# A change to a kernel

A Trainium2 kernel in raw Bass. Each change is traced through the code before it is run; then its result is given, and at the end why.

## The inputs

From the reference program:

~~~python
kernel_name = 'mk_flamingo_gated_d2_seqx_r8_8b44d5'
~~~

The reference program's inputs, by name, type and shape:

~~~text
x: float32 [8, 128, 256]
ctx_2048: float32 [8, 128, 256]
g_xattn: float32 [2]
g_ffn: float32 [2]
L0_xattn_ssm_kernel: float32 [16, 256]
L0_xattn_D: float32 [16]
L0_ffn_gate_w: float32 [32, 256]
L0_ffn_w_gate_up: float32 [32, 256, 352]
L0_ffn_w_down: float32 [32, 176, 256]
L0_ffn_ws_gate_up: float32 [256, 704]
L0_ffn_ws_down: float32 [352, 256]
L1_xattn_encoding: float32 [2, 1, 1, 256, 8]
L1_xattn_Wq: float32 [128, 128]
L1_xattn_bq: float32 [128]
L1_xattn_Wk: float32 [128, 128]
L1_xattn_bk: float32 [128]
L1_xattn_Wv: float32 [128, 128]
L1_xattn_bv: float32 [128]
L1_xattn_Wm: float32 [128, 128]
L1_xattn_bm: float32 [128]
L1_ffn_router_w: float32 [256, 8]
L1_ffn_Wa: float32 [8, 256, 128]
L1_ffn_Wb: float32 [8, 128, 256]
~~~

## The kernel

This version passes the check below. Parts that the changes do not touch are left out, as marked.

~~~python
from contextlib import ExitStack
import concourse.bass as bass
from concourse import mybir
F32 = mybir.dt.float32
BF16 = mybir.dt.bfloat16
I32 = mybir.dt.int32
U16 = mybir.dt.uint16
ALU = mybir.AluOpType
ACT = mybir.ActivationFunctionType
AX = mybir.AxisListType.X
B, S, L = 8, 128, 256
P = 128
LB = L // P
T = B * S
NH, HD = 16, 8
# ... lines 16 to 21 left out
MC, TC = 32, CAP - 32
# ... lines 23 to 28 left out
E1, TOPK1 = 8, 2
# ... lines 30 to 32 left out
UN = NH // 2
LEAD = 12
def build(nc, x, ctx_in, g_xattn, g_ffn, ssm, dskip, gate_w, wgu, wdn, wsgu, wsdn, enc,
          wq, bq, wk, bk, wv, bv, wm, bm, rw, wa, wb, out):
    es = ExitStack()
    with es:
        def sb(name, shape, dt=F32):
            return es.enter_context(nc.sbuf_tensor(name, shape, dt))
        def sem(name):
            return es.enter_context(nc.semaphore(name))
        kpad_d = nc.dram_tensor("kpad_d", [NH, P + L], F32, kind="Internal")
        rows_d = nc.dram_tensor("rows_d", [T + 1, RW0], F32, kind="Internal")
        kparts_d = nc.dram_tensor("kparts_d", [3, P, T * 2], BF16, kind="Internal")
        qparts_d = nc.dram_tensor("qparts_d", [5, P, T * 2], BF16, kind="Internal")
        X = sb("X", [P, B, L])
        XN = sb("XN", [P, B, L])
        CTX = sb("CTX", [P, B, L])
        XNT = CTX[:, :, :].rearrange("p b l -> p (b l)").rearrange("p (k t) -> p k t", k=LB)
        R1 = sb("R1", [P, 8192])
# ... lines 52 to 56 left out
        SA = sb("SA", [P, 3, T])
        WG = sb("WG", [P, 2 * NW, LB, 2 * INTER])
        WD = sb("WD", [P, 2 * NW, 2, L])
        IDF = sb("IDF", [P, P])
        IDB = sb("IDB", [P, P], BF16)
# ... lines 62 to 65 left out
        PWT = sb("PWT", [P, 2, P])
        BST = R1[0:6, 512:640]
# ... lines 68 to 71 left out
        RW = sb("RW", [P, LB, E1])
# ... lines 73 to 76 left out
        RS = sb("RS", [P, B])
# ... lines 78 to 88 left out
        PS = es.enter_context(nc.psum_tensor("PS", [P, 8, 512], F32))
        def r2(a, n, pat=None, **kw):
            v = R2[:, a:a + n]
            return v.rearrange(pat, **kw) if pat else v
# ... lines 93 to 102 left out
        KR = rope_views(SA[:, :, :].rearrange("p s n -> p (s n)")[:, 0:1024 + 768])
        EB = SA[:, 2, 0:512].rearrange("p (k f c) -> p k f c", k=LB, f=2)
        OH = r2(7632, 768 * B).bitcast(BF16).rearrange("p (b c e) -> p b c e", b=B, c=CAP)
        SGT = r2(3536, 3072, "p (u n) -> p u n", u=6)
        THS2 = r2(6608, 1024, "p (u n) -> p u n", u=2)
        THSX = XN[:, :, :].rearrange("p b l -> p (b l)").rearrange("p (u n) -> p u n", u=4)
        def tile_at(k):
            return 7632 + 896 * k if k < 7 else 3152 + 896 * (k - 7)
        def oht(k):
            return r2(tile_at(k), 512).bitcast(BF16)
        def yparts(k):
            return r2(tile_at(k) + 512, 384).bitcast(BF16).rearrange("p (s n) -> p s n", s=3)
        IOTE = R1[:, 7296:8064].bitcast(BF16).rearrange("p (c e) -> p c e", c=CAP)
        IOTT = r2(14208, 512).bitcast(U16)
        XG = r2(14720, 4 * RW0, "p (s n) -> p s n", s=4)
# ... lines 118 to 124 stand in the diff
        SPARE = [R1[:, i * (WGPAIR + WDPAIR):(i + 1) * (WGPAIR + WDPAIR)] for i in range(3)]
        def upw(n):
            p = n % NPAIR
            if p < NW:
                return WG[:, 2 * p:2 * p + 2, :, :]
            flat = (SPARE[p - NW][:, 0:WGPAIR] if p < 2 * NW else
                    SHW[:, :, :].rearrange("p k f -> p (k f)") if p == 2 * NW else CTXF[:, 0:WGPAIR])
# ... lines 132 to 140 left out
        def small(n):
            a = base[0]
            base[0] += n
            return r2(a, n)
# ... lines 145 to 147 left out
        C2 = small(512).rearrange("p (b g k) -> p b g k", b=B, g=NG)
        RK = small(64).rearrange("p (b g) -> p b g", b=B)
        SC = small(256).rearrange("p (b e) -> p b e", b=B)
        M8 = small(64).rearrange("p (b k) -> p b k", b=B)
        SS = small(256).rearrange("p (b e) -> p b e", b=B)
        EX = small(256).rearrange("p (b e) -> p b e", b=B)
# ... lines 154 to 159 stand in the diff
        SEL = small(256).rearrange("p (b e) -> p b e", b=B)
        VL = small(256)
        PKB = sb("PKB", [P, B, E0], BF16)
# ... lines 163 to 173 left out
        YR = sb("YR", [P, L])
# ... lines 175 to 180 left out
        KST = stacks(R1[:, 0:4096], (r2(8192, 2048), r2(0, 2048)))
        QST = stacks(R1[:, 4096:8192], (r2(10240, 2048), SAF[:, 0:2048]))
        QR = rope_views(WD[:, :, :, :].rearrange("p s f n -> p (s f n)"))
        PX = r2(2048, 4096, "p (s h m n) -> p s h m n", s=4, h=2, m=LB)
# ... lines 185 to 188 left out
        RO = r2(6336, 32, "p (m h) -> p m h", m=LB)
        ON = r2(6400, 256, "p (m d h) -> p m d h", m=LB, d=HD)
        OT = r2(6656, 256)
        TMP = r2(6912, 256)
        SQ = r2(7168, 256)
        OTS = r2(12288, 2048, "p (s q n) -> p s q n", s=2, q=NH // 4)
        V32 = r2(14336, 2048, "p (s m h c) -> p s m h c", s=2, m=LB, h=NH)
# ... lines 196 to 208 stand in the diff
        EQ4 = small4(64).rearrange("p (b e) -> p b e", b=B)
        PF4 = small4(64).rearrange("p (b e) -> p b e", b=B)
        EX4 = small4(64).rearrange("p (b e) -> p b e", b=B)
        C4 = small4(8)
        S4 = small4(8)
        RM4 = sb("RM4", [P, B, E1])
        CP = sb("CP", [P, B, 3, E1], BF16)
        CPT = sb("CPT", [3 * E1, T], BF16)
        SELE = sb("SELE", [3 * E1, E1, P], BF16)
        ld_ctx, ld_x, ld_ssm, ld_w, ld_enc, ld_g, ld_sh = (sem(n) for n in (
            "ld_ctx", "ld_x", "ld_ssm", "ld_w", "ld_enc", "ld_g", "ld_sh"))
        ld_up = [sem(f"ld_up{i}") for i in range(NPAIR)]
        ld_down = [sem(f"ld_down{i}") for i in range(NPAIR)]
        kpad_out, ld_tt, const_ok, kpad_ok = (sem(n) for n in ("kpad_out", "ld_tt", "const_ok", "kpad_ok"))
        cr_ok = sem("cr_ok")
        dve_step, act_step, pool_step = sem("dve_step"), sem("act_step"), sem("pool_step")
        job_pe, job_act = sem("job_pe"), sem("job_act")
        kv_ready, conv_done, z_done, ol_done = sem("kv_ready"), sem("conv_done"), sem("z_done"), sem("ol_done")
        kp_pe, kp_free, kp_parts, kp_out = sem("kp_pe"), sem("kp_free"), sem("kp_parts"), sem("kp_out")
        cast_in, cast_out, k_sum, k_rest = sem("cast_in"), sem("cast_out"), sem("k_sum"), sem("k_rest")
        enc_ok, f_ok = sem("enc_ok"), sem("f_ok")
        ln_var, ln_pow, ln_ok = sem("ln_var"), sem("ln_pow"), sem("ln_ok")
        ot_pe, ot_x = sem("ot_pe"), sem("ot_x")
        rows_out, zrow_out = sem("rows_out"), sem("zrow_out")
        xt_pe, xt_act = sem("xt_pe"), sem("xt_act")
        lg_pe, ss_ok, ex_ok, selb_ok, pos_pe = (sem(n) for n in ("lg_pe", "ss_ok", "ex_ok", "selb_ok", "pos_pe"))
        sh_pe, sh_th, sh_act, sh_bank = sem("sh_pe"), sem("sh_th"), sem("sh_act"), sem("sh_bank")
        oh_ok, oht_ok, ix_pe, ix_ok = (sem(n) for n in ("oh_ok", "oht_ok", "ix_pe", "ix_ok"))
        xg_in = [sem(f"xg_in{i}") for i in range(4)]
        xb_pe, xb_act, gu_pe, th_ok, at_ok, y_pe, y_ok = (sem(n) for n in (
            "xb_pe", "xb_act", "gu_pe", "th_ok", "at_ok", "y_pe", "y_ok"))
        as_ok, at_pe = sem("as_ok"), sem("at_pe")
        vl_ok, exn_ok, wts_out, ws_ok = sem("vl_ok"), sem("exn_ok"), sem("wts_out"), sem("ws_ok")
        ixs_ok, ixt_pe, pad_ok = sem("ixs_ok"), sem("ixt_pe"), sem("pad_ok")
        mo_pe, mo_x = sem("mo_pe"), sem("mo_x")
        qp_pe, qp_free, qp_parts = sem("qp_pe"), sem("qp_free"), sem("qp_parts")
        qp_out = [sem(f"qp_out{c}") for c in range(B // 2)]
        st_in = [sem(f"st_in{s}") for s in range(NPLACE)]
        s_pe, s_max, ms_ok, mt_pe, mr_ok = (sem(n) for n in ("s_pe", "s_max", "ms_ok", "mt_pe", "mr_ok"))
        mrow_in, st_pe, p_ok, pv_pe = (sem(n) for n in ("mrow_in", "st_pe", "p_ok", "pv_pe"))
        on_ok, ont_pe, ot_ok, wm_pe, x3_ok = (sem(n) for n in ("on_ok", "ont_pe", "ot_ok", "wm_pe", "x3_ok"))
# ... lines 250 to 255 stand in the diff
        HB = B // 2
        LN2, LN3, LN4 = 2, 2 + B // 2, 2 + B
        QC = B // 2
        RISE = 4
        EARLY = LEAD - RISE // 2
        NMAX = B * NH // 2
        QBANK = (6, 4, 0)
# ... lines 263 to 268 stand in the diff
        def column(k):
            g, t = divmod(k, 3)
            return 3 * g + 2 if t == 2 else 3 * (2 * (g % 2) + t) + g // 2
        block = es.enter_context(nc.Block())
        @block.sync
        def _(sp):
            sp.dma_start(KPAD[:, P:P + L], ssm).then_inc(ld_ssm, 16)
            sp.dma_start(DSK[:, :], dskip.rearrange("(h a) -> h a", a=1)).then_inc(ld_ssm, 16)
            sp.dma_start(CTX[:, :, :], ctx_in.rearrange("b s l -> s b l")).then_inc(ld_ctx, 16)
            sp.dma_start(X[:, :, :], x.rearrange("b s l -> s b l")).then_inc(ld_x, 16)
# ... lines 279 to 281 left out
            tap = bass.AP(tensor=kpad_d, offset=1, ap=[[1, P], [P + L, NH], [1, L]])
# ... lines 283 to 309 left out
            sp.dma_start(rows_d.ap()[1:T + 1, L:RW0].rearrange("(b s) e -> s b e", b=B), EX).then_inc(wts_out, 16)
            sp.wait_ge(sh_pe, 6)
# ... lines 312 to 324 left out
            sp.dma_start(WA, wa.rearrange("e (k p) r -> p e k r", p=P)).then_inc(ld_ab, 16)
            sp.dma_start(WB, wb.rearrange("e p n -> p e n")).then_inc(ld_ab, 16)
            def stack(b, which):
                for r in range(3):
                    rows = slice(3 * HD * r, 3 * HD * r + 3 * HD)
                    dst, src, part = (KST, kparts_d, 0) if which == "k" else (QST, qparts_d, r)
# ... lines 331 to 348 left out
            sp.wait_ge(kp_out, 16 * QC)
# ... lines 350 to 358 left out
            sp.wait_ge(mo_pe, QC)
# ... lines 360 to 367 left out
            for b in range(B):
                if b + 1 < B:
                    maxrow(b + 1)
                if b + NPLACE < B:
                    sp.wait_ge(st_pe, NH * (b + 1))
                    stack(b + NPLACE, "k")
                    sp.wait_ge(qp_out[(b + NPLACE) // 2], 32)
# ... lines 375 to 385 stand in the diff
            n = [0]
            def done(ins):
                n[0] += 1
                ins.then_inc(pool_step, 1)
                pool.wait_ge(pool_step, n[0])
            done(pool.memset(IDF[:, :], 0.0))
            done(pool.affine_select(out=IDF[:, :], in_=IDF[:, :], compare_op=ALU.not_equal, fill=1.0,
                                    base=0, pattern=[[-1, P]], channel_multiplier=1))
            pool.tensor_copy(IDB[:, :], IDF[:, :]).then_inc(const_ok, 1)
            pool.memset(MH[:, :], -0.5).then_inc(const_ok, 1)
            rk = [0]
            def root(a, z):
# ... lines 398 to 400 left out
                r, v, t = RSB[:, a:z], RSA[:, a:z], RS[:, a:z]
# ... lines 402 to 405 left out
                pool.tensor_tensor(t, t, r, ALU.mult).then_inc(ln_pow, 1)
                pool.wait_ge(ln_pow, rk[0])
            root(0, HB)
            root(HB, B)
            def kpart(c, s):
# ... lines 411 to 413 left out
                dst = KR["a"] if s == 0 else KR["parts"][:, 2, :]
# ... lines 415 to 462 left out
            done(pool.memset(SELE[:, :, :], 0.0))
            for s in range(3):
                done(pool.affine_select(out=SELE[:, :, :], in_=SELE[:, :, :], compare_op=ALU.not_equal,
                                        fill=1.0, base=-s * E1, pattern=[[-1, E1], [0, P]],
                                        channel_multiplier=1))
            for c in range(QC):
                root(2 * c, 2 * c + 2)
            pool.wait_ge(job_act, 12)
            pool.iota(IOTE, [[1, CAP], [0, E0]], base=0, channel_multiplier=0,
                      allow_small_or_imprecise_dtypes=True).then_inc(const_ok, 1)
# ... lines 473 to 478 stand in the diff
            pool.wait_ge(zrow_out, 16)
            for k in range(KT0):
                if k >= 4:
                    pool.wait_ge(xb_pe, k - 3)
                    pool.wait_ge(ws_ok, k - 3)
# ... lines 484 to 494 stand in the diff
                for m in range(LB):
                    ins = pool.tensor_copy(V32[:, b % 2, m, :, 0:HD + 1], V9[:, m, b, :, :])
# ... lines 497 to 506 left out
            for b in range(B):
                pool.wait_ge(tmp_ok, b + 1)
                pool.tensor_tensor(X[:, b, :], X[:, b, :], TMP, ALU.add).then_inc(x3_ok, 1)
# ... lines 510 to 516 stand in the diff
        def _(act):
            act.dma_start(GR[:, 0:2], g_xattn.partition_broadcast(P)).then_inc(ld_g, 16)
# ... lines 519 to 525 left out
            act.dma_start(RW[:, :, :], rw.rearrange("(k p) e -> p k e", p=P)).then_inc(ld_w, 16)
            jn = [0]
            def job(dst, src):
                act.wait_ge(job_pe, jn[0] + 1)
                act.activation(dst, src, ACT.Copy).then_inc(job_act, 1)
                jn[0] += 1
            def bank(i, w=512):
                return PS[:, i, 0:w]
            def cast(parts, a, c, s, q):
# ... lines 535 to 540 left out
                act.activation(parts[:, s, :], a, ACT.Copy).then_inc(cast_out, 1)
            for g in range(4):
                job(KT[:, 4 * g:4 * g + 4, :].rearrange("p k c -> p (k c)"), bank(g % 2))
            half = "(a t s) -> a t s"
            for i, v in enumerate((bk, bq)):
                act.dma_start(BST[2 * i:2 * i + 1, :], v.rearrange("(a n) -> a n", a=1)).then_inc(ld_w, 16)
                src = v.rearrange(half, t=2, s=NH)
                dst = BST[2 * i + 1:2 * i + 2, :].rearrange("p (a t s) -> p a t s", t=2, s=NH)
# ... lines 549 to 563 left out
            for i, w in enumerate((0, 2)):
                src = WT[:, w, :].rearrange("p (a t s) -> p a t s", t=2, s=NH)
                dst = PWT[:, i, :].rearrange("p (a t s) -> p a t s", t=2, s=NH)
                for t in range(2):
                    act.activation(dst[:, :, t, :], src[:, :, 1 - t, :], ACT.Copy).then_inc(f_ok, 1)
# ... lines 569 to 571 left out
            for c in range(QC):
                act.wait_ge(xt_pe, c + 1)
                act.activation(XNT[:, :, c * 256:c * 256 + 256], bank(6 + c % 2).rearrange("p (k n) -> p k n", k=LB),
                               ACT.Copy).then_inc(xt_act, 1)
            def shared(u):
                act.wait_ge(sh_pe, u + 1)
                if u == 0:
                    act.wait_ge(kp_out, 16 * QC)
# ... lines 580 to 586 left out
                act.activation(SA[0:m, f, n2 * 512:n2 * 512 + 512], PS[0:m, b0 + 1, :], ACT.Copy).then_inc(sh_bank, 1)
                act.wait_ge(act_step, u + 2)
                act.activation(ths(u)[0:m, :], ths(u)[0:m, :], ACT.Copy, bias=1.0).then_inc(sh_th, 1)
            shared(0)
            act.wait_ge(ss_ok, 1)
            act.activation(EX, SS, ACT.Exp).then_inc(ex_ok, 1)
            for u in range(1, 4):
                shared(u)
            def xbcopy(k):
# ... lines 596 to 599 left out
                if t < 2:
                    act.activation(XB[:, t, :, :], PS[:, 7, 0:256], ACT.Copy).then_inc(xb_act, 1)
                    return
                act.wait_ge(pad_ok, 1)
                src = PS[:, 7, 0:256].rearrange("p (q v c) -> p q v c", v=2, c=TC)
                for v in range(2):
                    dst = XBZ[:, v, :, :].rearrange("p k (j w c) -> p (k j) w c", w=2, c=TC)
# ... lines 607 to 613 left out
            def atcopy(k):
# ... lines 615 to 622 left out
                act.wait_ge(pad_ok, 2)
                src = PS[0:HI, 6, 0:256].rearrange("p (q v c) -> p q v c", v=2, c=TC)
                for v in range(2):
                    dst = ATZ[:, v, :, :].rearrange("p f (j w c) -> p (f j) w c", w=2, c=TC)
# ... lines 627 to 641 left out
            def exps(H):
# ... lines 643 to 646 left out
                act.activation(PX[:, G % 4, H % 2].rearrange("p m n -> p (m n)"), PS[:, H % 2, :], ACT.Exp,
                               scale=sc).then_inc(p_ok, 1)
            def heads4(Q):
                b, q = divmod(Q, NH // 4)
# ... lines 651 to 653 left out
                act.activation(OTS[:, b % 2, q, :], PS[:, 6, 0:L], ACT.Copy).then_inc(ots_ok, 1)
            def turned(b):
# ... lines 656 to 658 left out
                act.activation(OT, PS[:, 7, 0:L], ACT.Copy).then_inc(ot_ok, 1)
            def gated(b):
                act.wait_ge(wm_pe, b + 1)
                if b >= 1:
                    act.wait_ge(x3_ok, b)
                act.activation(TMP, PS[:, 7, L:2 * L], ACT.Identity, bias=BMG[:, 0:1], scale=TGT[:, 1:2])\
# ... lines 665 to 675 stand in the diff
                    exps(2 * (b * UN + g) + 1)
                    if b == 0 and g in (5, 7):
                        cast(QR["parts"], QR["a"], QC - 1, (g - 5) // 2, True)
                    if g % 2 == 1 and b * UN + g >= 3:
                        heads4((b * UN + g) // 2 - 1)
                    if b >= 1 and g == 5:
                        turned(b - 1)
                    if b >= 1 and g == 6:
# ... lines 684 to 714 stand in the diff
            jn = [0]
            def job(parts):
# ... lines 717 to 723 left out
            def turn(src, off, idn=IDF, m=P):
# ... lines 725 to 727 left out
            for g in range(4):
                lb, b0 = divmod(4 * g, B)
                job([turn(CR[:, b0 + i, lb, :], i * P) for i in range(4)])
            for g in (0, 2, 1, 3):
                lb, b0 = divmod(4 * g, B)
                pe.wait_ge(ln_ok, 1 + b0 // HB)
# ... lines 734 to 788 left out
            pe.wait_ge(kp_free, QC)
            pe.wait_ge(job_act, NJ)
            for c in range(QC):
                pe.wait_ge(ln_ok, LN2 + c + 1)
                if c >= 2:
                    pe.wait_ge(xt_act, c - 1)
# ... lines 795 to 799 left out
                if c >= 1:
                    pe.wait_ge(xt_act, c)
                    logits0(c - 1)
            pe.wait_ge(xt_act, QC)
            logits0(QC - 1).then_inc(lg_pe, 1)
            pe.wait_ge(ld_sh, 48)
            pe.wait_ge(ot_x, 4)
            def shared(u):
# ... lines 808 to 816 left out
                last.then_inc(sh_pe, 1)
# ... lines 818 to 829 left out
            for b in range(B):
                pe.wait_ge(oh_ok, b + 1)
# ... lines 832 to 905 left out
            def combine(k, b):
                for s in range(3):
                    last = pe.matmul(place(b), oht(k)[:, b * P:b * P + P], yparts(k)[:, s, :], start=False, stop=True,
                                     skip_group_check=True)
# ... lines 910 to 948 left out
            def smax(M):
# ... lines 950 to 952 left out
                if M == 1:
                    pe.wait_ge(mo_x, QC)
                if g == 0:
                    pe.wait_ge(st_in[b % NPLACE], 16 * 6 * (b // NPLACE + 1) + 16)
                if M >= 2:
                    pe.wait_ge(s_max, M - 1)
# ... lines 959 to 966 left out
            def maxturn(b):
# ... lines 968 to 970 left out
                elif b == 1:
                    pe.wait_ge(qp_free, QC + 1)
# ... lines 973 to 987 left out
            while early:
                smax(early.pop(0))
                if early and early[0] == 2:
                    pe.wait_ge(ln_ok, LN3 + QC - 1)
# ... lines 992 to 994 left out
            def scores(H):
# ... lines 996 to 998 left out
                if H == 0:
                    pe.wait_ge(qp_free, QC - 1)
                if H >= 2:
                    pe.wait_ge(p_ok, H - 1)
# ... lines 1003 to 1009 left out
            def values(Q, m):
                b, q = divmod(Q, NH // 4)
                if m == 0:
                    pe.wait_ge(p_ok, 4 * Q + 4)
# ... lines 1014 to 1017 left out
                for j in range(4):
                    last = pe.matmul(PS[32 * j:32 * j + 32, 6, 0:L], V32[:, b % 2, m, 4 * q + j, :],
# ... lines 1020 to 1022 left out
            def back(b, n):
                pe.wait_ge(ots_ok, (NH // 4) * (b + 1))
                if n == 1:
# ... lines 1026 to 1031 stand in the diff
                    pe.wait_ge(mr_ok, 2)
                for q in range(NH // 4):
                    last = pe.transpose(PS[:, 7, q * P:q * P + P], OTS[:, b % 2, q, n * P:n * P + P], IDF[:, :])
                last.then_inc(on_pe, 1)
            def outturn(b):
                pe.wait_ge(on_ok, 2 * b + 2)
                if b + 2 < B:
                    pe.wait_ge(mr_ok, b + 3)
                for n in range(LB):
                    last = pe.transpose(PS[:, 7, n * P:n * P + P], ON[:, n].rearrange("p d h -> p (d h)"), IDF[:, :])
                last.then_inc(ont_pe, 1)
            def project(b):
                pe.wait_ge(ot_ok, b + 1)
                for j in range(4):
                    last = pe.matmul(PS[32 * j:32 * j + 32, 7, 256:512], WT[:, 3, 32 * j:32 * j + 32], OT, start=True, stop=True)
                last.then_inc(wm_pe, 1)
            def xturn(b):
# ... lines 1049 to 1055 stand in the diff
                if i == 0:
                    pe.wait_ge(ln_ok, LN4)
                    pe.wait_ge(mr_ok, 1)
                else:
                    pe.wait_ge(qp_free, QC)
# ... lines 1061 to 1066 stand in the diff
                    scores(2 * G)
                    if q:
                        smax(q.pop(0))
# ... lines 1070 to 1072 left out
                    if G < RISE // 2:
                        smax(q.pop(0))
                    if b == 0 and g in (2, 3):
                        qlast(g - 2)
                    if g == NH - LEAD and b + 1 < B:
# ... lines 1078 to 1083 stand in the diff
                        if g == 3:
                            back(b - 1, 1)
                        if g == 5:
# ... lines 1087 to 1158 stand in the diff
            n = [0]
            def done(ins):
                n[0] += 1
                ins.then_inc(dve_step, 1)
                dve.wait_ge(dve_step, n[0])
            def bc(v, shape, axis):
                return v.unsqueeze(axis).to_broadcast(shape)
            lk = [0]
            def stats(bs):
                for b in bs:
                    ins = dve.bn_stats(STT[:, b, :], X[:, b, :])
                done(ins)
                for b in bs:
                    ins = dve.bn_aggr(MV[:, b, :], STT[:, b, :])
                done(ins)
                dve.tensor_scalar(RSA[:, bs[0]:bs[-1] + 1], MV[:, bs[0]:bs[-1] + 1, 1], EPS, None, ALU.add)\
                    .then_inc(ln_var, 1)
            def apply(bs):
                lk[0] += 1
                dve.wait_ge(ln_pow, lk[0])
                for b in bs:
                    ins = dve.tensor_scalar(XN[:, b, :], X[:, b, :], MV[:, b, 0:1], RS[:, b:b + 1],
                                            ALU.subtract, ALU.mult)
                ins.then_inc(ln_ok, 1)
# ... lines 1183 to 1201 left out
            def rope(c, R, bias, sem_pe, sem_free, sem_parts, cast0, b0):
# ... lines 1203 to 1212 left out
                def add_up():
                    dve.wait_ge(sem_free, c + 1)
                    dve.tensor_tensor(R["a"], R["a"], R["b"], ALU.add)\
                        .then_inc(cast_in if cast0 >= QC else k_sum, 1)
# ... lines 1217 to 1266 left out
            dve.wait_ge(lg_pe, 1)
# ... lines 1268 to 1284 left out
            dve.tensor_tensor(SS, SC, bc(M8[:, :, 0], sh3, 2), ALU.subtract).then_inc(ss_ok, 1)
# ... lines 1286 to 1300 left out
            dve.tensor_tensor(EX, EX, bc(SE, sh3, 2), ALU.mult).then_inc(exn_ok, 1)
# ... lines 1302 to 1309 left out
            for b in range(B):
                dve.tensor_tensor(OH[:, b, 0:CAP, :], bc(PKB[:, b, :], [P, CAP, E0], 1), IOTE, ALU.is_equal)\
                    .then_inc(oh_ok, 1)
# ... lines 1313 to 1326 left out
            def shared(u):
                n2, f = divmod(u, 3)
                m = SHF[f][1]
                dst = SA[0:m, f, n2 * 512:n2 * 512 + 512]
                dve.wait_ge(sh_th, u + 1)
                done(dve.tensor_tensor(SGT[0:m, u, :], SGT[0:m, u, :], ths(u)[0:m, :], ALU.mult))
                dve.tensor_tensor(dst, dst, SGT[0:m, u, :], ALU.mult).then_inc(sh_act, 1)
# ... lines 1334 to 1377 left out
            def rowmax(M):
                dve.wait_ge(s_pe, M + 1)
                bk = 4 - 2 * (M % 2)
                dve.tensor_reduce(MX[:, 2 * (M % UN):2 * (M % UN) + 2, :].rearrange("p h m -> p (h m)"),
                                  PS[:, bk:bk + 2, :].rearrange("p a n -> p (a n)")
                                  .rearrange("p (m n) -> p m n", n=L), AX, ALU.max).then_inc(s_max, 1)
            def maxparts(b):
                dve.wait_ge(s_max, UN * (b + 1))
                if b >= 1:
                    dve.wait_ge(ms_ok, b)
                if b >= 1:
                    dve.wait_ge(mt_pe, b)
                m = MX[:, :, :].rearrange("p h m -> p (h m)")
                done(dve.tensor_scalar(MS[:, 0, :], m, -1.0, None, ALU.mult))
                done(dve.scalar_tensor_tensor(out=MXR[:, :], in0=m, scalar=-1.0, in1=MS[:, 0, :], op0=ALU.mult,
                                              op1=ALU.subtract))
                done(dve.tensor_copy(MS[:, 1, :], MXR[:, :]))
                dve.tensor_tensor(MS[:, 2, :], MXR[:, :], MS[:, 1, :], ALU.subtract).then_inc(ms_ok, 1)
            def maxcopy(b):
                dve.wait_ge(mt_pe, b + 1)
                if b >= 1:
                    dve.wait_ge(mrow_in, 48 * b)
                dve.tensor_copy(MR[0:96, :], PS[0:96, 7, 0:64].bitcast(BF16)).then_inc(mr_ok, 1)
# ... lines 1401 to 1410 left out
            for g in range(1, QC - 1):
                steps = qrope(g - 1)
# ... lines 1413 to 1418 left out
            steps = qrope(QC - 2)
# ... lines 1420 to 1428 left out
            def normal(b, m):
                dve.wait_ge(on_pe, 2 * b + m + 1)
                if b >= 1 and m == 0:
                    dve.wait_ge(ont_pe, b)
                o = PS[:, 7, :].rearrange("p (h c) -> p h c", h=NH)
                done(dve.reciprocal(RO[:, m, :], o[:, :, HD]))
                dve.tensor_tensor(ON[:, m], o[:, :, 0:HD].rearrange("p h d -> p d h"),
                                  bc(RO[:, m, :], [P, HD, NH], 1), ALU.mult).then_inc(on_ok, 1)
            q = list(range(EARLY, NMAX))
            def asknorm(c):
                dve.wait_ge(nq_ok, HB * (c + 1))
                dve.tensor_scalar(RSA[:, c * HB:c * HB + HB], NQ[:, c * HB:c * HB + HB], 1e-24, None, ALU.max)\
                    .then_inc(ln_var, 1)
            last2 = range(B - 2, B)
            def qlast(i):
                dve.wait_ge(qp_pe, QC + i)
                if i == 0:
                    dve.wait_ge(qp_parts, QC - 1)
                dve.scalar_tensor_tensor(out=two(QR["b" if i else "a"]), in0=two(PS[:, 7, :]),
                                         scalar=BT[:, 2 + i:3 + i], in1=bc(FQ[:, i, :], [P, 2, L], 1),
                                         op0=ALU.add, op1=ALU.mult).then_inc(qp_free, 1)
            def qlastsum():
                dve.wait_ge(qp_free, QC + 1)
# ... lines 1452 to 1492 stand in the diff
                    dve.tensor_tensor(eq, lg, bc(m8[:, :, TOPK1 - 1], s8, 2), ALU.is_equal)
                    done(dve.tensor_tensor(gt, lg, bc(m8[:, :, TOPK1 - 1], s8, 2), ALU.is_gt))
                    dve.tensor_tensor(lg, lg, bc(m8[:, :, 0], s8, 2), ALU.subtract).then_inc(ss4_ok, 1)
                def second():
                    done(dve.tensor_reduce(c4, gt, AX, ALU.add))
                    done(dve.tensor_scalar(c4, c4, -1.0, float(TOPK1), ALU.mult, ALU.add))
                    done(dve.tensor_tensor_scan(pf.rearrange(fl), rm.rearrange(fl), eq.rearrange(fl), 0.0,
                                                ALU.mult, ALU.add))
                    done(dve.tensor_tensor(pf, pf, bc(c4, s8, 2), ALU.is_le))
                    done(dve.tensor_tensor(eq, eq, pf, ALU.mult))
                    done(dve.tensor_tensor(gt, gt, eq, ALU.add))
                def third():
                    dve.wait_ge(ex4_ok, c + 1)
                    done(dve.tensor_tensor(ex, ex, gt, ALU.mult))
                    done(dve.tensor_reduce(s4, ex, AX, ALU.add))
                    done(dve.reciprocal(s4, s4))
                    done(dve.tensor_tensor(ex, ex, bc(s4, s8, 2), ALU.mult))
                    done(dve.tensor_copy(cp[:, :, 0, :], ex))
                    done(dve.tensor_tensor(ex, ex, cp[:, :, 0, :], ALU.subtract))
# ... lines 1512 to 1544 stand in the diff
                    for g in range(2):
                        v = X[:, 4 * c + 2 * g:4 * c + 2 * g + 2, :].rearrange("p b l -> p (b l)")
                        dve.scalar_tensor_tensor(out=v, in0=PS[:, 2 * c + g, :], scalar=TGT[:, 3:4], in1=v,
                                                 op0=ALU.mult, op1=ALU.add).then_inc(o_ok, 1)
# ... lines 1549 to 1570 left out
~~~

## The check

Each version is built for the chip and then run in the instruction-level simulator with its race detector on. The run must end, and the outputs must be finite and agree with the reference within bounds. A version can fail by a data race, a semaphore race, a deadlock, NaN or inf, wrong values, a read of memory that it has not written, or a refusal by the build. The simulator fills memory that was never written with NaN and refuses most reads of bytes that still belong to an earlier tile.

## Change 1, to the kernel above

~~~diff
--- before.py
+++ after.py
@@ -118,7 +118,6 @@
         XB = r2(15872, 512, "p (s k n) -> p s k n", s=2, k=LB)
         CTXF = CTX[:, :, :].rearrange("p b l -> p (b l)")
         XNF = XN[:, :, :].rearrange("p b l -> p (b l)")
-        XBZ = CTXF[:, 1408:1920].rearrange("p (v k n) -> p v k n", v=2, k=LB)
         ATZ = R1[0:HI, 7296:7808].rearrange("p (v f n) -> p v f n", v=2, f=2)
         WGPAIR = 2 * LB * 2 * INTER
         WDPAIR = 2 * 2 * L
@@ -154,6 +153,7 @@
         GTR = small(256).rearrange("p (b e) -> p b e", b=B)
         EQ = small(256).rearrange("p (b e) -> p b e", b=B)
         PF = small(256).rearrange("p (b e) -> p b e", b=B)
+        XBZ = C2[:, :, :, :].rearrange("p b g k -> p (b g k)").rearrange("p (v k n) -> p v k n", v=2, k=LB)
         IXS = C1[0:96, :, :, :].rearrange("p b g k -> p (b g k)")
         CNT = small(8)
         SE = small(8)
@@ -196,13 +196,13 @@
         WGF = WG[:, :, :, :].rearrange("p s k f -> p (s k f)")
         WA = WGF[:, 0:2048].rearrange("p (e k r) -> p e k r", e=E1, k=LB)
         WB = WGF[:, 2048:4096].rearrange("p (e n) -> p e n", e=E1)
-        CB = r2(12288, 1024, "p (s n) -> p s n", s=2)
-        AE = r2(13312, 1024, "p (s n) -> p s n", s=2)
-        b4 = [14592]
+        CB = R1[:, 0:1024].rearrange("p (s n) -> p s n", s=2)
+        AE = R1[:, 1024:2048].rearrange("p (s n) -> p s n", s=2)
+        b4 = [2048]
         def small4(n):
             a = b4[0]
             b4[0] += n
-            return r2(a, n)
+            return R1[:, a:a + n]
         LG4 = small4(64).rearrange("p (b e) -> p b e", b=B)
         M84 = small4(64).rearrange("p (b e) -> p b e", b=B)
         GT4 = small4(64).rearrange("p (b e) -> p b e", b=B)
@@ -250,6 +250,7 @@
         ots_ok, on_pe, tmp_ok, v32_ok, nq_ok, bmg_ok = (sem(n) for n in (
             "ots_ok", "on_pe", "tmp_ok", "v32_ok", "nq_ok", "bmg_ok"))
         ld_ab, c_ok, ct_pe, ct_ok = (sem(n) for n in ("ld_ab", "c_ok", "ct_pe", "ct_ok"))
+        lgr_ok = sem("lgr_ok")
         ss4_ok, ex4_ok = sem("ss4_ok"), sem("ex4_ok")
         cb_pe, cb_ok, a_pe, ae_ok, o_pe, o_ok, out_dma = (sem(n) for n in (
             "cb_pe", "cb_ok", "a_pe", "ae_ok", "o_pe", "o_ok", "out_dma"))
@@ -263,6 +264,10 @@
         SHB = (4, 2, 4, 2, 2, 2)
         SHFREE = (0, 0, 1, 2, 4, 5)
         NJ = 16
+        def logit_bank(c):
+            return PS[:, 6 if c else 7, 256:256 + HB * E1]
+        def weight_bank(u):
+            return (2 if u < E1 else 6) + u % 2
         def experts(k):
             g, t = divmod(k, 3)
             return [8 * g + 4 * t + j for j in range(4)]
@@ -375,11 +380,11 @@
                     stack(b + NPLACE, "q")
                 if b == 0:
                     qout(QC - 1)
-            for c in range(2):
-                sp.wait_ge(o_ok, 2 * c + 2)
-                sp.dma_start(out.rearrange("b s l -> s b l")[:, 4 * c:4 * c + 4, :], X[:, 4 * c:4 * c + 4, :])\
+            for g in range(QC):
+                sp.wait_ge(o_ok, g + 1)
+                sp.dma_start(out.rearrange("b s l -> s b l")[:, 2 * g:2 * g + 2, :], X[:, 2 * g:2 * g + 2, :])\
                   .then_inc(out_dma, 16)
-            sp.wait_ge(out_dma, 32)
+            sp.wait_ge(out_dma, 16 * QC)
             sp.wait_ge(zrow_out, 16)
         @block.gpsimd
         def _(pool):
@@ -473,6 +478,10 @@
             pool.wait_ge(ot_pe, 4)
             pool.iota(IOTT, [[1, T]], base=1, channel_multiplier=0,
                       allow_small_or_imprecise_dtypes=True).then_inc(const_ok, 1)
+            pool.wait_ge(ss_ok, 1)
+            pool.memset(XBZ, 0.0).then_inc(pad_ok, 1)
+            pool.wait_ge(oh_ok, B)
+            pool.memset(ATZ, 0.0).then_inc(pad_ok, 1)
             pool.wait_ge(ix_ok, 1)
             pool.wait_ge(rows_out, 16)
             pool.wait_ge(wts_out, 16)
@@ -484,11 +493,6 @@
                 pool.indirect_dma_start(XG[:, k % 4, :], None, rows_d.ap(),
                                         bass.IndirectOffsetOnAxis(ap=IX[:, column(k):column(k) + 1], axis=0))\
                     .then_inc(xg_in[k % 4], 16)
-                if k == 2:
-                    pool.wait_ge(sh_pe, 6)
-                    pool.memset(XBZ, 0.0).then_inc(pad_ok, 1)
-                    pool.wait_ge(oh_ok, B)
-                    pool.memset(ATZ, 0.0).then_inc(pad_ok, 1)
             def padded(b):
                 if b >= 2:
                     pool.wait_ge(pv_pe, (NH // 4) * (b - 1))
@@ -510,7 +514,7 @@
                 if b + 2 < B:
                     padded(b + 2)
                 root(b, b + 1)
-                if b == B - 3:
+                if b == B - 4:
                     root(0, HB)
             root(HB, B)
         @block.scalar
@@ -665,11 +669,24 @@
                     .then_inc(tmp_ok, 1)
             def xturned(b):
                 act.wait_ge(xt_pe, 4 + b + 1)
-                act.activation(XNT[:, :, b * P:b * P + P], PS[:, 3 if b == B - 1 else 7, 0:L].rearrange("p (k t) -> p k t", k=LB), ACT.Copy)\
+                act.activation(XNT[:, :, b * P:b * P + P], PS[:, 6 if b == B - 1 else 7, 0:L].rearrange("p (k t) -> p k t", k=LB), ACT.Copy)\
                     .then_inc(xt_act, 1)
                 if b >= 1:
                     act.wait_ge(nq_ok, b)
                 act.activation(SQ, XN[:, b, :], ACT.Square, accum_out=NQ[:, b:b + 1]).then_inc(nq_ok, 1)
+            def ex4(c):
+                act.wait_ge(ss4_ok, c + 1)
+                act.activation(EX4[:, c * HB:c * HB + HB, :], LG4[:, c * HB:c * HB + HB, :], ACT.Exp)\
+                    .then_inc(ex4_ok, 1)
+            def ctturned(c):
+                act.wait_ge(ct_pe, c + 1)
+                act.activation(CPT[:, c * 512:c * 512 + 512], PS[0:24, 7 if c else 3, :].bitcast(BF16)[:, c * 512:c * 512 + 512],
+                               ACT.Copy).then_inc(ct_ok, 1)
+            def weightcopy(u):
+                act.wait_ge(cb_pe, u + 1)
+                if u >= 2:
+                    act.wait_ge(ae_ok, u - 1)
+                act.activation(CB[:, u % 2, :], bank(weight_bank(u)), ACT.Copy).then_inc(cb_ok, 1)
             for b in range(B):
                 for g in range(UN):
                     exps(2 * (b * UN + g))
@@ -684,31 +701,27 @@
                         gated(b - 1)
                     if b >= 2 and g == 7:
                         xturned(b - 2)
-            def ex4(c):
-                act.wait_ge(ss4_ok, c + 1)
-                act.activation(EX4[:, c * HB:c * HB + HB, :], LG4[:, c * HB:c * HB + HB, :], ACT.Exp)\
-                    .then_inc(ex4_ok, 1)
-            def ctturned(c):
-                act.wait_ge(ct_pe, c + 1)
-                act.activation(CPT[:, c * 512:c * 512 + 512], PS[0:24, 3, :].bitcast(BF16)[:, c * 512:c * 512 + 512],
-                               ACT.Copy).then_inc(ct_ok, 1)
+                    if b == B - 2 and g == 4:
+                        ex4(0)
+                    if b == B - 2 and g == 7:
+                        ctturned(0)
+                    if b == B - 1 and g in (2, 4):
+                        weightcopy((g - 2) // 2)
             heads4(B * NH // 4 - 1)
-            ex4(0)
+            weightcopy(2)
+            weightcopy(3)
             turned(B - 1)
+            weightcopy(4)
             gated(B - 1)
-            ctturned(0)
             xturned(B - 2)
-            for u in range(2 * E1):
-                act.wait_ge(cb_pe, u + 1)
-                if u >= 2:
-                    act.wait_ge(ae_ok, u - 1)
-                act.activation(CB[:, u % 2, :], bank(6 + u % 2), ACT.Copy).then_inc(cb_ok, 1)
-                if u == 2:
-                    xturned(B - 1)
-                if u == 3:
-                    ex4(1)
-                if u == 6:
-                    ctturned(1)
+            weightcopy(5)
+            weightcopy(6)
+            xturned(B - 1)
+            weightcopy(7)
+            ex4(1)
+            ctturned(1)
+            for u in range(E1, 2 * E1):
+                weightcopy(u)
         @block.tensor
         def _(pe):
             pe.wait_ge(const_ok, 1)
@@ -1026,6 +1039,8 @@
                     pe.wait_ge(on_ok, 2 * b + 1)
                 elif b >= 2:
                     pe.wait_ge(xt_act, 4 + b - 1)
+                    if b == B - 3:
+                        pe.wait_ge(lgr_ok, 1)
                 elif b == 1:
                     pe.wait_ge(tmp_ok, 1)
                 else:
@@ -1049,7 +1064,7 @@
                 pe.wait_ge(ln_ok, LN4 + b + 1)
                 pe.wait_ge(tmp_ok, min(b + 2, B))
                 for k in range(LB):
-                    last = pe.transpose(PS[:, 3 if b == B - 1 else 7, k * P:k * P + P], XN[:, b, k * P:k * P + P], IDF[:, :])
+                    last = pe.transpose(PS[:, 6 if b == B - 1 else 7, k * P:k * P + P], XN[:, b, k * P:k * P + P], IDF[:, :])
                 last.then_inc(xt_pe, 1)
             q = list(range(EARLY, NMAX))
             def qlast(i):
@@ -1061,6 +1076,52 @@
                 rhs = XN[:, B - 2:B, :].rearrange("p b n -> p (b n)")
                 pe.matmul(PS[:, 7, :], PWT[:, 1, :] if i else WT[:, 2, :], rhs, start=True, stop=True)\
                     .then_inc(qp_pe, 1)
+            def logits(c):
+                for b in range(c * HB, c * HB + HB):
+                    pe.wait_ge(xt_act, 4 + b + 1)
+                    for k in range(LB):
+                        last = pe.matmul(logit_bank(c)[:, (b - c * HB) * E1:(b - c * HB + 1) * E1], XNT[:, k, b * P:b * P + P], RW[:, k, :],
+                                         start=(k == 0), stop=(k == 1))
+                last.then_inc(lg_pe, 1)
+            def ctturn(c):
+                pe.wait_ge(c_ok, c + 1)
+                if c == 0:
+                    pe.wait_ge(s_max, NMAX)
+                dst = PS[0:3 * E1, 7 if c else 3, :].bitcast(BF16)
+                for b in range(c * HB, c * HB + HB):
+                    last = pe.transpose(dst[:, b * P:b * P + P], CP[:, b].rearrange("p s e -> p (s e)"), IDB[:, :])
+                last.then_inc(ct_pe, 1)
+            def inner(u):
+                c, e = divmod(u, E1)
+                if u == 0:
+                    pe.wait_ge(s_max, NMAX)
+                    pe.wait_ge(ld_ab, 32)
+                if u == E1:
+                    pe.wait_ge(xt_act, 4 + B)
+                if u >= 2:
+                    pe.wait_ge(ae_ok, u - 1)
+                for k in range(LB):
+                    last = pe.matmul(PS[:, 4 + u % 2, :], WA[:, e, k, :], XNT[:, k, c * 512:c * 512 + 512],
+                                     start=(k == 0), stop=(k == 1))
+                last.then_inc(a_pe, 1)
+            def weights(u):
+                c, e = divmod(u, E1)
+                if e == 0:
+                    pe.wait_ge(ct_ok, c + 1)
+                if u >= 2:
+                    pe.wait_ge(cb_ok, u - 1)
+                pe.matmul(PS[:, weight_bank(u), :], SELE[:, e, :], CPT[:, c * 512:c * 512 + 512], start=True,
+                          stop=True).then_inc(cb_pe, 1)
+            def outer(u):
+                c, e = divmod(u, E1)
+                if u == 0:
+                    pe.wait_ge(p_ok, B * NH)
+                pe.wait_ge(ae_ok, u + 1)
+                for t in range(4):
+                    last = pe.matmul(PS[:, 2 * c + t // 2, (t % 2) * L:(t % 2) * L + L],
+                                     AE[:, u % 2, t * P:t * P + P], WB[:, e, :],
+                                     start=(e == 0 and t % 2 == 0), stop=True, skip_group_check=True)
+                last.then_inc(o_pe, 1)
             for b in range(B):
                 for g in range(UN):
                     G = b * UN + g
@@ -1078,6 +1139,13 @@
                         maxturn(b + 1)
                     if g == 7 and b >= 2:
                         xturn(b - 2)
+                    if b == B - 2 and g == 1:
+                        logits(0)
+                    if b == B - 2 and g == 6:
+                        ctturn(0)
+                    if b == B - 1 and g in (0, 2):
+                        inner(g // 2)
+                        weights(g // 2)
                     if b >= 1:
                         if g == 2:
                             back(b - 1, 0)
@@ -1087,72 +1155,31 @@
                             outturn(b - 1)
                         if g == 6:
                             project(b - 1)
-            def logits(c):
-                for b in range(c * HB, c * HB + HB):
-                    pe.wait_ge(xt_act, 4 + b + 1)
-                    for k in range(LB):
-                        last = pe.matmul(PS[:, 2, b * E1:b * E1 + E1], XNT[:, k, b * P:b * P + P], RW[:, k, :],
-                                         start=(k == 0), stop=(k == 1))
-                last.then_inc(lg_pe, 1)
-            def ctturn(c):
-                pe.wait_ge(c_ok, c + 1)
-                if c == 1:
-                    pe.wait_ge(xt_act, 4 + B)
-                dst = PS[0:3 * E1, 3, :].bitcast(BF16)
-                for b in range(c * HB, c * HB + HB):
-                    last = pe.transpose(dst[:, b * P:b * P + P], CP[:, b].rearrange("p s e -> p (s e)"), IDB[:, :])
-                last.then_inc(ct_pe, 1)
-            def inner(u):
-                c, e = divmod(u, E1)
-                if u >= 2:
-                    pe.wait_ge(ae_ok, u - 1)
-                for k in range(LB):
-                    last = pe.matmul(PS[:, 4 + u % 2, :], WA[:, e, k, :], XNT[:, k, c * 512:c * 512 + 512],
-                                     start=(k == 0), stop=(k == 1))
-                last.then_inc(a_pe, 1)
-            def weights(u):
-                c, e = divmod(u, E1)
-                if e == 0:
-                    pe.wait_ge(ct_ok, c + 1)
-                if u == 1:
-                    pe.wait_ge(xt_act, 4 + B - 1)
-                if u >= 2:
-                    pe.wait_ge(cb_ok, u - 1)
-                pe.matmul(PS[:, 6 + u % 2, :], SELE[:, e, :], CPT[:, c * 512:c * 512 + 512], start=True,
-                          stop=True).then_inc(cb_pe, 1)
             values(B * NH // 4 - 1, 0)
             values(B * NH // 4 - 1, 1)
-            pe.wait_ge(p_ok, B * NH)
-            pe.wait_ge(s_max, NMAX)
-            logits(0)
-            back(B - 1, 0)
-            pe.wait_ge(ld_ab, 32)
-            inner(0)
-            back(B - 1, 1)
-            inner(1)
-            outturn(B - 1)
-            project(B - 1)
-            ctturn(0)
-            xturn(B - 2)
-            weights(0)
-            weights(1)
             for u in range(2 * E1):
-                c, e = divmod(u, E1)
-                pe.wait_ge(ae_ok, u + 1)
-                for t in range(4):
-                    last = pe.matmul(PS[:, 2 * c + t // 2, (t % 2) * L:(t % 2) * L + L],
-                                     AE[:, u % 2, t * P:t * P + P], WB[:, e, :],
-                                     start=(e == 0 and t % 2 == 0), stop=True, skip_group_check=True)
-                last.then_inc(o_pe, 1)
-                if u == 1:
-                    pe.wait_ge(ct_ok, 1)
-                    xturn(B - 1)
+                outer(u)
+                if u < 2:
+                    back(B - 1, u)
                 if u == 2:
+                    outturn(B - 1)
+                if u == 3:
+                    project(B - 1)
+                    xturn(B - 2)
+                if u == 5:
                     logits(1)
-                if u == 5:
-                    ctturn(1)
                 if u + 2 < 2 * E1:
                     inner(u + 2)
+                if u == 4:
+                    weights(u + 2)
+                    xturn(B - 1)
+                elif u == 6:
+                    continue
+                elif u == 7:
+                    ctturn(1)
+                    weights(8)
+                    weights(9)
+                elif u + 2 < 2 * E1:
                     weights(u + 2)
         @block.vector
         def _(dve):
@@ -1452,41 +1479,18 @@
                 dve.tensor_tensor(QR["a"], QR["a"], QR["b"], ALU.add).then_inc(cast_in, 1)
             late = [lambda: (dve.wait_ge(mo_x, QC), stats(last2)), lambda: apply(last2), lambda: qlast(0),
                     lambda: qlast(1), qlastsum, lambda: None, qrope(QC - 1)[2], lambda: None, qrope(QC - 1)[3]]
-            for b in range(B):
-                for g in range(UN):
-                    if b >= 2 and g == 0:
-                        dve.wait_ge(x3_ok, b - 1)
-                        stats([b - 2])
-                    if g == NH - LEAD and b + 1 < B:
-                        maxparts(b + 1)
-                    for _ in range(2 if b * UN + g < RISE // 2 else 1):
-                        if q:
-                            rowmax(q.pop(0))
-                    if late:
-                        late.pop(0)()
-                    if g == NH - LEAD and b + 1 < B:
-                        maxcopy(b + 1)
-                    if b >= 2 and g == 1:
-                        apply([b - 2])
-                    if b == B - 1 and g == 2:
-                        asknorm(0)
-                    if b >= 1:
-                        if g == 2:
-                            normal(b - 1, 0)
-                        if g == 3:
-                            normal(b - 1, 1)
             def route(c):
                 half = slice(c * HB, c * HB + HB)
                 lg, m8, gt, eq, pf, ex = (v[:, half, :] for v in (LG4, M84, GT4, EQ4, PF4, EX4))
                 c4, s4, cp, rm = C4[:, half], S4[:, half], CP[:, half], RM4[:, half, :]
                 s8 = [P, HB, E1]
                 def first():
-                    if c == 1:
-                        lk[0] += 1
-                        dve.wait_ge(ln_pow, lk[0])
+                    lk[0] += 1
+                    dve.wait_ge(ln_pow, lk[0])
                     dve.wait_ge(lg_pe, 2 + c)
-                    done(dve.tensor_tensor(lg, PS[:, 2, c * HB * E1:(c + 1) * HB * E1]
-                                           .rearrange("p (b e) -> p b e", b=HB), bc(RS[:, half], s8, 2), ALU.mult))
+                    dve.tensor_tensor(lg, logit_bank(c).rearrange("p (b e) -> p b e", b=HB), bc(RS[:, half], s8, 2),
+                                      ALU.mult).then_inc(lgr_ok, 1)
+                    dve.wait_ge(lgr_ok, c + 1)
                     for b in range(HB):
                         ins = dve.max(m8[:, b, :], lg[:, b, :])
                     done(ins)
@@ -1512,33 +1516,59 @@
                     done(dve.tensor_copy(cp[:, :, 1, :], ex))
                     dve.tensor_tensor(cp[:, :, 2, :], ex, cp[:, :, 1, :], ALU.subtract).then_inc(c_ok, 1)
                 return [first, second, third]
-            lk[0] += 1
-            dve.wait_ge(ln_pow, lk[0])
-            dve.wait_ge(x3_ok, B - 1)
-            stats([B - 2])
-            apply([B - 2])
-            steps = route(0)
-            steps.pop(0)()
-            normal(B - 1, 0)
-            steps.pop(0)()
-            normal(B - 1, 1)
-            steps.pop(0)()
-            dve.wait_ge(x3_ok, B)
-            stats([B - 1])
-            for u in range(2 * E1):
+            def gatemul(u):
                 dve.wait_ge(cb_ok, u + 1)
                 dve.wait_ge(a_pe, u + 1)
                 if u >= 2:
                     dve.wait_ge(o_pe, u - 1)
                 dve.tensor_tensor(AE[:, u % 2, :], PS[:, 4 + u % 2, :], CB[:, u % 2, :], ALU.mult)\
                     .then_inc(ae_ok, 1)
-                if u == 0:
+            route0 = route(0)
+            for b in range(B):
+                for g in range(UN):
+                    if b >= 2 and g == 0:
+                        dve.wait_ge(x3_ok, b - 1)
+                        stats([b - 2])
+                        if b == B - 2:
+                            asknorm(0)
+                    if g == NH - LEAD and b + 1 < B:
+                        maxparts(b + 1)
+                    for _ in range(2 if b * UN + g < RISE // 2 else 1):
+                        if q:
+                            rowmax(q.pop(0))
+                    if late:
+                        late.pop(0)()
+                    if g == NH - LEAD and b + 1 < B:
+                        maxcopy(b + 1)
+                    if b >= 2 and g == 1:
+                        apply([b - 2])
+                    if b == B - 2 and g in (2, 4, 5):
+                        route0.pop(0)()
+                    if b >= 1:
+                        if g == 2:
+                            normal(b - 1, 0)
+                        if g == 3:
+                            normal(b - 1, 1)
+                    if b == B - 1 and g in (5, 6):
+                        gatemul(g - 5)
+            dve.wait_ge(x3_ok, B - 1)
+            stats([B - 2])
+            apply([B - 2])
+            normal(B - 1, 0)
+            for u in range(2, 2 * E1):
+                gatemul(u)
+                if u == 2:
+                    normal(B - 1, 1)
+                if u == 4:
+                    dve.wait_ge(x3_ok, B)
+                    stats([B - 1])
+                if u == 5:
                     apply([B - 1])
-                if u == 2:
+                if u == 6:
                     asknorm(1)
-                    steps = route(1)
-                if 3 <= u < 6:
-                    steps.pop(0)()
+                if u == 7:
+                    for step in route(1):
+                        step()
                 if u % E1 == E1 - 1:
                     c = u // E1
                     dve.wait_ge(o_pe, E1 * (c + 1))
~~~

### Trace

1. Hunks in order.
- XBZ moves from CTXF 1408:1920 onto C2 (512 words).
- CB, AE and small4 move from R2 to R1 0:1024, 1024:2048 and 2048 upward.
- `lgr_ok`, `logit_bank` (c=0: bank 7, c=1: bank 6, columns 256:288) and `weight_bank` (2/3, then 6/7) are new.
- The output DMA goes in four pairs.
- Pool clears XBZ and ATZ earlier; `root(0, HB)` moves to b=4.
- ACT: xturned(7) reads bank 6; ex4(0), ctturned(0) and weightcopy 0 and 1 enter the main loop; the tail is reordered.
- PE: back(5,0) waits `lgr_ok`; xturn(7) writes bank 6; logits(0), ctturn(0), inner and weights 0 and 1 enter the loop; the tail is reordered.
- DVE: asknorm(0) and route(0) move to b=6, gatemul 0 and 1 to b=7; the tail is reordered.

2. XBZ on C2. The memset waits `ss_ok` 1. The last reads of C2 are in left-out lines, so nothing can be shown against it. ATZ lies on IOTE (R1 7296 upward), whose printed reader is the OH loop; `pool.wait_ge(oh_ok, B)` covers all eight reads.

3. Do CB, AE and small4 overwrite live keys? `KST = stacks(R1[:, 0:4096], (r2(8192, 2048), r2(0, 2048)))` suggests four places of 2048 words. R1 0:2048 then last holds b=4 and 2048:4096 holds b=5. LG4 is first written in b=6, g=2, after `lg_pe` 2. The logits(0) matmuls stand on PE behind all of b=5, and matmuls complete in program order. CB is first written in b=7. The small tiles end near 2448. No overlap shows.

4. Root order. At b=6, g=0, DVE issues stats([4]), then asknorm(0); Pool at b=4 runs root(4,5), then root(0,4). `nq_ok` 4 comes from xturned(3) at b=5, g=7. apply([4]) takes the first result and route0's first step the next. Counts and order agree.

5. Bank 7 for logits(0), at b=6, g=1. The first matmul waits only `xt_act` 5, while xturned(3) reads bank 7 for `xt_act` 8. Can they overlap? scores(98) stands in front and waits `p_ok` 97, so exps(96) has finished. That ACT instruction is in b=6, g=0, behind xturned(3) in b=5, g=7, and the Trainium skill's PSUM page says the ScalarE queue is strict FIFO. Ordered. back(5,0) then waits `lgr_ok` 1, so the DVE read has finished too.

6. Banks 2 to 5. The q list reaches M=63 at b=6, g=3. ctturn(0), at b=6, g=6, waits `s_max` 64; c_ok needs DVE's third step at g=5, which needs ACT's ex4(0) at g=4. No cycle. weights(0) waits `ct_ok` 1 before weights(1) uses bank 3. Inner uses banks 4 and 5 after s_max 64. outer(0) waits `p_ok` 128 before banks 0 and 1.

7. Does the tail deadlock?
- u=0: back(7,0) needs heads4(31) and xt_act 10, both reachable.
- u=2: outturn(7) needs normal(7,1), after gatemul(2), whose weights and inner were issued at u=0.
- u=3: project(7), then xturn(6) waits tmp_ok 8; gated(7) stands behind weightcopy(4), fed at u=2.
- u=4: xturn(7) waits apply([7]), behind gatemul(5), fed at u=3.
- u=5: logits(1) needs xturned(7), behind weightcopy(6), fed by weights(6) at u=4.
- u=7: ctturn(1) needs route(1), after gatemul(7), fed at u=5; weights(8) and weights(9) then wait ct_ok 2 and cb_ok 7 and 8.
All waits can be met.

8. Bank 6 at u=4 and u=5. PE's last act of u=4 is xturn(7): two transposes into `PS[:, 6, 0:256]`, then xt_pe 12. ACT's xturned(7) waits for that, reads bank 6 columns 0:256 and raises xt_act to 12. PE goes on with outer(5), then logits(1), whose output is `PS[:, 6, 256:288]`. Its loop begins at b=4 with `pe.wait_ge(xt_act, 4 + b + 1)`: the value is 9. b=5 asks 10, b=6 asks 11, and only b=7 asks 12.

9. Is 11 already present while ACT still reads? The increment to 11 is xturned(6), earlier in ACT's list; it is followed by weightcopy(5), weightcopy(6), then xturned(7). So six matmuls, for b=4, 5 and 6, may write bank 6 while xturned(7) reads it. The columns differ, but the bank and all four quadrants are the same.

10. Does another wait close that? outer(5) waits `ae_ok` 6. gatemul(5) waits cb_ok 6 (weightcopy(5)), a_pe 6 and o_pe 4. Weightcopy(5) stands before xturned(7), and gatemul(5) precedes apply([7]), which xturn(7) itself needed. So ae_ok 6 says nothing about xturned(7). No p_ok wait remains, since all exps ended before. inner(7) and weights(7) come after logits(1). The first PE wait that implies the ACT read is xt_act 12, for b=7. Nothing orders the pair.

11. Weight of that. The Trainium skill's PSUM page says two engines on one bank and quadrant collide even at disjoint columns, and that guarding must go by bank. The former logits used bank 2 and the former xturn(7) bank 3, so the pairing is new. ACT is likely quick here while outer(5) occupies PE, so an overlap in time is not certain, but an ordering check would see the missing edge.

12. Remaining places. DVE's first step of route(1) waits lg_pe 3 before reading bank 6; weights(8) comes after ct_ok 2, hence after that read. ctturn(1) uses bank 7 after c_ok 2, long after xturned(6). outer(8) writes bank 2 after ae_ok 9, hence after weightcopy(7). The output DMAs wait for o_ok 1 to 4, one per two-batch add, and total 64 increments. These hold.

13. Forecast. Values, counts and progress look sound on the printed lines. The one fault is the unordered bank 6 pair, the matmuls of logits(1) for b=4 to 6 against ACT's read in xturned(7). It should be reported as a bank conflict, with some chance that the timing hides it.

Verdict before the run: it fails with a data race (chance of passing: 23 in 100).

### Result

The version failed with a data race.

~~~text
PsumBankConflict: PSUM bank conflict (core 0): Activation READ(PS) and the earlier PE WRITE(PS) both use PSUM bank 6, partitions 0-31, and nothing orders them: the earlier instruction is PE instruction #3374 and engine Activation is only synchronized with PE instructions through #3364.
Prior Instruction I-5502 :  PE Matmult out=[dt.float32@PS_set+3344:[[4096, 128], [1, 8]]] in=[dt.float32@RW_set+8:[[16, 128], [1, 8]], dt.float32@CTX_set+1792:[[2048, 128], [1, 128]]] start_tensor_calc=False stop_tensor_calc=True tile_size=(128, 128) tile_position=(0, 0) 
Current Instruction I-1448 : ACT Activation wait:S[xt_pe]>=12 out=[dt.float32@CTX_set+896:[[2048, 128], [1024, 2], [1, 128]]] in=[dt.float32@PS_set+3072:[[4096, 128], [1, 256]], 0, 1, 0] func=ActivationFunctionType.Copy  update:S[xt_act]++1
~~~

## Trying a fix

Steps 8 to 10 found this fault. PS 3344 is bank 6, column 272: PE #3374 is the b=6, k=1 matmul of logits(1), beside xturned(7)'s ACT read at 3072. ACT has synchronized with PE only through #3364. The first matmul must follow xt_act 12.

~~~diff
--- before.py
+++ after.py
@@ -1168,4 +1168,5 @@
                     xturn(B - 2)
                 if u == 5:
+                    pe.wait_ge(xt_act, 4 + B)
                     logits(1)
                 if u + 2 < 2 * E1:
~~~

The twelfth increment of xt_act comes from xturned(7), so all eight matmuls of logits(1) now follow its read. Progress is unchanged: the b=7 matmuls already asked for 12, and xturned(7) needs only weightcopy(5), weightcopy(6) and xturn(7), all fed by u=4. The later bank 6 writes stand behind ct_ok 2. The remaining risk is a later fault, or one resting on left-out lines, that the report hid. Chance of passing: 86 in 100.

The patched version passed the check.

The run confirms that the added wait removes the reported conflict and lets the program finish; the patched version was not run on a chip. The patch cures the fault: it puts a PE wait where no edge stood. It gives up the overlap of the six matmuls for b = 4, 5 and 6 with ACT's read in `xturned(B - 1)`, and keeps the change whole. In `logits(1)` the waits for 9 to 12 now hold at once. `logits(0)` needs no such line, as step 5 shows.

## Why change 1 failed

The Trainium skill's PSUM page gives the deciding rule: exclusion goes by bank and quadrant, so disjoint columns do not help. It reports status 1004 and mostly wrong data for colliding reads, so on a chip the result could be wrong when the two overlap. Before the change separate banks kept these accesses apart: the logits were written to bank 2, and `xturned(B - 1)` read bank 3. Each of the rising waits guards one batch's data in XNT; only the last, for 12, also orders its matmuls after the bank 6 read.

The trace in hindsight. The forecast was right. Steps 8 to 10 decided it, and they hold. Step 2 left the readers of C2 open, since they stand in left-out lines, and step 3 guessed four stack places from the `stacks` arguments. The result settles the doubt in step 11: the checker does report the missing edge. With one added wait the patched version passed, so the tail's waits in steps 7 and 12 can be met in the simulator.

To carry over. When a result is moved into a PSUM bank whose other columns another engine still reads, in the same quadrants, check that the first matmul there, and not only the last, is ordered after that read, by its own wait or by an earlier one. A wait inside a loop that rises with the batch protects only the trip that asks for the count which that read raises, and what the engine does after that trip.
